# A change to a kernel

A Trainium2 kernel in raw Bass. Each change is traced through the code before it is run; then its result is given, and at the end why.

## The inputs

From the reference program:

~~~python
kernel_name = 'mk_conv_attn_hybrid_d2_conv_nchw128_r2_171883'
~~~

The reference program's inputs, by name, type and shape:

~~~text
x: float32 [4, 64, 32, 32]
L0_conv_wq: float32 [32, 64]
L0_conv_wk: float32 [32, 64]
L0_conv_wv: float32 [32, 64]
L0_conv_wo: float32 [64, 32]
L1_attn_Wq: float32 [64, 512]
L1_attn_Wk: float32 [64, 512]
L1_attn_Wv: float32 [64, 512]
L1_attn_Wo: float32 [512, 64]
L1_ffn_W: float32 [64, 64]
L1_ffn_V: float32 [64, 64]
L1_ffn_gamma: float32 [64]
L1_ffn_beta: float32 [64]
~~~

## The kernel

This version passes the check below. Parts that the changes do not touch are left out, as marked.

~~~python
import concourse.bass as bass
from concourse import mybir
from contextlib import ExitStack
B, C, N = 4, 64, 1024
MC = 32
H, D = 8, 64
P = 128
NT = N // P
CW = 512
NC = N // CW
TPC = CW // P
UNITS = B * H
PO = C + 1
ST_RING, MX_RING, P_RING, E_RING = 3, 2, 12, 6
REST_LAG = 3
KEYS_SLOT, KEYS_SLOT3 = 3, 9
LN1_SLOT = 8
LN3_SLOTS = (8, 9, 10)
LN_EPS = 1e-5
LAG = 5
HALF_SWEEPS = 4
FULL_SWEEPS = 7
RESIDUAL_LIMIT = 2.0 ** -21
K_IDENT, K_AVG, K_MASK_T, K_MASK_R, K_DIFF = 0, 128, 256, 384, 512
CONST_COLS = 640
NEG = -1e30
# ... lines 27 to 39 left out
        self.prep = sem(f"{tag}_prep_in_psum")
# ... lines 41 to 44 left out
class Phase:
    def __init__(self, causal, prep, dve_items):
        self.causal = causal
        self.items = []
# ... lines 49 to 53 left out
        self.last = [max(i for i, it in enumerate(self.items) if it[0] == c) for c in range(NC)]
# ... lines 55 to 62 left out
        self.prep = prep
        self.nprep = prep + len(self.maxes) + 1
        self.dve_items = sorted(dve_items)
        self.pool_items = [i for i in range(self.n) if i not in dve_items]
    def rest_wait(self, s, u, n):
        if n in self.dve_items:
            return s.rest_dve, u * len(self.dve_items) + self.dve_items.index(n) + 1
        return s.rest_pool, u * len(self.pool_items) + self.pool_items.index(n) + 1
    def back(self, u, n, k):
        return (u, n - k) if n >= k else (u - 1, n - k + self.n)
def build(nc, x_cm, x_tm, conv_w, conv_proj, w_q, w_k, w_v, w_o, ffn, gb, const, out):
    f32, f16, bf16, i32 = mybir.dt.float32, mybir.dt.float16, mybir.dt.bfloat16, mybir.dt.int32
    ALU, ACT, AX = mybir.AluOpType, mybir.ActivationFunctionType, mybir.AxisListType.X
    ds = bass.ds
    CONV = Phase(causal=False, prep=6, dve_items={1, 4, 7, 10, 13})
    ATTN = Phase(causal=True, prep=2, dve_items={2, 6, 10})
    SCALE = float(D) ** -0.5
    ctx = ExitStack()
    with ctx:
        def sb(name, shape, dt=f32):
            return ctx.enter_context(nc.sbuf_tensor(name, shape, dt))
        def sem(name):
            return ctx.enter_context(nc.semaphore(name))
        xc = sb("x_channels", [C, B * N])
        tok = sb("tokens", [P, NT * B * C])
        cw = sb("conv_weights", [C, 3 * P])
        cproj = sb("conv_projection", [P, PO])
        wq = sb("w_q", [C, H * D])
        wk = sb("w_k", [C, H * D])
        wv = sb("w_v", [C, H * D])
        wo = sb("w_o", [P, H // 2, C])
        ffn_w = sb("ffn_weights", [P, 2, P])
        gbt = sb("gamma_beta", [P, 2])
        cst = sb("constants", [P, CONST_COLS])
        ident16 = sb("identity_fp16", [P, P], f16)
        identbf = sb("identity_bf16", [P, P], bf16)
        masks = sb("causal_masks", [P, 2, P], bf16)
        wqT = sb("wq_pairs_T", [P, H // 2, P])
        wkT = sb("wk_pairs_T", [P, H // 2, P])
        wvT = sb("wv_pairs_T", [P, H // 2, P])
        a_hi = sb("qk_matrix_high", [P, H * P], f16)
        a_lo = sb("qk_matrix_low", [P, H * P], f16)
        proj = sb("attn_projection", [P, H * PO])
        cxs = sb("conv_keys", [P, B * N], f16)
# ... lines 107 to 122 left out
        mv = sb("ln_mean_var", [P, NT * B, 2])
        mv_one = sb("ln_mean_var_of_one_tile", [P, 2])
        rstd = sb("ln_rstd", [P, NT * B])
        var_eps = sb("ln_var_eps", [P, NT * B])
        nwt = sb("newton_scratch", [P, NT * B])
        xh = sb("ln_out", [P, NT * C])
        xh3 = sb("ln3_tokens", [P, NT * B * C])
        xh3T = sb("ln3_channels", [P, 2 * N])
        t2T = sb("tokens_channels", [P, 2 * N])
        wx = sb("wx", [P, 2 * N])
        wx16 = sb("wx_fp16", [P, 2 * N], f16)
        v16 = sb("v_fp16", [P, P], f16)
        y16 = [sb(f"y_fp16_{i}", [P, 2, N + 1], f16) for i in range(2)]
        y32 = [sb(f"y_{i}", [P, 2, N + 1]) for i in range(2)]
        zsw = sb("pre_activation", [P, 4, CW])
        bst = sb("bn_stats", [P, 4, 6])
        bmv = sb("bn_mean_var", [P, 2])
        bmc = sb("bn_mean", [P, 2])
        bwk = sb("bn_scratch", [P, 8])
        dmax = sb("last_step_max", [P, 2])
        flag = sb("not_solved", [1, 2], i32)
        zseq = sb("seq_pre_activation", [P, 2])
        diff = zsw[:].rearrange("p k c -> p (k c)")
        outt = xh3T
        banks = [ctx.enter_context(nc.psum_tensor(f"bank{i}", [P, CW], f32)) for i in range(8)]
        ST, MX, ZT, PJ = banks[0:3], banks[3:5], banks[5:7], banks[7]
        cs, as_ = Sems(sem, "conv"), Sems(sem, "attn")
        s_x = [sem(f"x_loaded_{b}") for b in range(B)]
        s_cw = sem("conv_weights_loaded")
        s_tok = sem("tokens_loaded")
        s_w = sem("attn_weights_loaded")
        s_cst = sem("constants_loaded")
        s_ffn = sem("ffn_loaded")
        s_init = sem("dve_constants_ready")
        s_pinit = sem("pool_constants_ready")
        s_wt = sem("transposed_weights_in_psum")
        s_wtc = sem("transposed_weights_copied")
        s_am = sem("qk_and_projection_matrices_in_psum")
        s_ahi = sem("qk_matrix_high_ready")
        s_amd = sem("attn_matrices_ready")
# ... lines 163 to 191 left out
        CHAIN = [0]
        def by_head(t, r):
            return t[:].rearrange("p (g r c) -> p g r c", r=2, c=P)[:, :, r, :]
        def link(ins):
            CHAIN[0] += 1
            ins.then_inc(s_chain, 1)
            nc.vector.wait_ge(s_chain, CHAIN[0])
        def pe_prep_wait(ph, s, u, k):
            g = u * ph.nprep + k
            if not isinstance(g, int) or g >= MX_RING:
                nc.tensor.wait_ge(s.prep_used, g - MX_RING + 1)
        def pe_bank(ph, par, k):
            return MX[(par * ph.nprep + k) % MX_RING]
        def pe_queries(ph, s, u, par, b, h, k):
            pe_prep_wait(ph, s, u, k)
            o = pe_bank(ph, par, k)
            r = xs[:, ds(b * N + k * CW, CW)]
            nc.tensor.matmul(o[:], a_hi[:, ds(h * P, P)], r, start=True, stop=False)
            nc.tensor.matmul(o[:], a_lo[:, ds(h * P, P)], r, start=False, stop=True).then_inc(s.prep, 1)
        def pe_conv_prep(ph, s, u, par, k):
            pe_prep_wait(ph, s, u, k)
            o = pe_bank(ph, par, k)
            if k < 4:
                w = cw[:, (k // 2) * P:(k // 2 + 1) * P]
                nc.tensor.matmul(o[:], w, xc[:, u * N + (k % 2) * CW:u * N + (k % 2 + 1) * CW],
                                 start=True, stop=True).then_inc(s.prep, 1)
            else:
                for t in range(TPC):
                    g = u * N + ((k - 4) * TPC + t) * P
                    last = nc.tensor.matmul(o[:, t * P:(t + 1) * P], xc[:, g:g + P], cw[:, 2 * P:3 * P],
                                            start=True, stop=True)
                last.then_inc(s.prep, 1)
        def pe_rowmax(ph, s, u, par, keys, b, i):
            t, part, k0, w, diag = ph.maxes[i]
            pe_prep_wait(ph, s, u, ph.prep + i)
            o = pe_bank(ph, par, ph.prep + i)
            if ph.causal:
                nc.tensor.wait_ge(s.cast, u * NC + t // TPC + 1)
            else:
                nc.tensor.wait_ge(s.prep_used, u * ph.nprep + 4)
            ins = nc.tensor.matmul(o[:, 0:w], q_hi[par][:, t * P:(t + 1) * P], keys[:, ds(b * N + k0, w)],
                                   start=True, stop=not diag)
            if diag:
                ins = nc.tensor.matmul(o[:, w - P:w], identbf[:], masks[:, 1, :], start=False, stop=True)
            ins.then_inc(s.prep, 1)
        def pe_max_transpose(ph, s, u, par):
            k = ph.nprep - 1
            pe_prep_wait(ph, s, u, k)
            nc.tensor.wait_ge(s.rowmax, u + 1)
            nc.tensor.transpose(pe_bank(ph, par, k)[0:NT, 0:P], m8[par][:], cst[:, K_IDENT:K_IDENT + P]) \
                .then_inc(s.prep, 1)
        def pe_scores(ph, s, u, par, keys, b, n, first_unit):
            c, j, off, diag = ph.items[n]
            g = u * ph.n + n
            if not (first_unit and n < ST_RING):
                nc.tensor.wait_ge(s.probs, g - ST_RING + 1)
            if n == 0:
                nc.tensor.wait_ge(s.maxrow, 16 * (u + 1))
                nc.tensor.wait_ge(s.prep_used, (u + 1) * ph.nprep)
            o = ST[n % ST_RING] if ph.n % ST_RING == 0 else ST[(par_base(ph, u) + n) % ST_RING]
            lhs = keys[:, ds(b * N + j * P, P)]
            lo, hi = c * CW + off, (c + 1) * CW
            nc.tensor.matmul(o[:, off:CW], lhs, q_hi[par][:, lo:hi], start=True, stop=False)
            ins = nc.tensor.matmul(o[:, off:CW], lhs, q_lo[par][:, lo:hi], start=False, stop=not diag)
            if diag:
                ins = nc.tensor.matmul(o[:, off:off + P], identbf[:], masks[:, 0, :], start=False, stop=True)
            ins.then_inc(s.scores, 1)
        def par_base(ph, u):
            return u * ph.n if isinstance(u, int) else 0
        def slot(ph, u, n, ring):
            return n % ring if ph.n % ring == 0 else (par_base(ph, u) + n) % ring
        def pe_values(ph, s, u, values, b, n, first_unit):
            c, j, off, _ = ph.items[n]
            if n == ph.first[c] and not first_unit:
                nc.tensor.wait_ge(s.zcopied, u * NC + c - 1)
            nc.tensor.wait_ge(s.probs, u * ph.n + n + 1)
            rs, rv = ph.rest_wait(s, u, n)
            nc.tensor.wait_ge(rs, rv)
            q = slot(ph, u, n, P_RING)
            lhs = values[:, ds((b * NT + j) * P, P)]
            nc.tensor.matmul(ZT[c][:, off:CW], lhs, p_hi[:, q, off:CW], start=(n == ph.first[c]), stop=False)
            nc.tensor.matmul(ZT[c][:, off:CW], lhs, p_lo[:, q, off:CW], start=False,
                             stop=(n == ph.last[c])).then_inc(s.values, 1)
        def pe_project(ph, s, u, pr, c, first_unit):
            nc.tensor.wait_ge(s.zcopied, u * NC + c + 1)
            if not (first_unit and c == 0):
                nc.tensor.wait_ge(s.scaled, u * NC + c)
            for t in range(TPC):
                last = nc.tensor.matmul(PJ[:, t * PO:(t + 1) * PO], zs[:, c, t * P:(t + 1) * P], pr,
                                        start=True, stop=True)
            last.then_inc(s.projected, 1)
        def value_slots(ph):
            return LAG
        def proj_slot(ph, c):
            return ph.last[c] + LAG + 3
        def pe_unit(ph, s, u, par, keys, values, b, pr, prev, nxt, first, keys_slot=None, keys_batch=None):
            for n in range(ph.n):
                if nxt is not None and n == 0:
# ... lines 290 to 308 left out
        def pe_drain(ph, s, u, values, b, pr):
            for n in range(ph.n, ph.n + LAG):
                pe_values(ph, s, u, values, b, n - LAG, False)
            pe_project(ph, s, u, pr, NC - 1, False)
        def a_slot_steps(ph, n):
            if ph.causal:
                table = {0: range(0, 2)}
                for i in range(6):
                    table[2 + i] = range(2 + 2 * i, 4 + 2 * i)
                table[9] = range(14, 15)
            else:
                table = {0: range(0, 2), 1: range(2, 4), 2: range(4, 6)}
                for i in range(8):
                    table[3 + i] = range(6 + 2 * i, 8 + 2 * i)
                table[12] = range(22, 23)
            return table.get(n, range(0))
        def half_of(steps, n, half):
            if n == 0:
                return [] if half else list(steps)
            return list(steps)[1:] if half else list(steps)[:1]
        def pe_a_step(ph, s, u, par, keys, b, h, k):
            if k < ph.prep:
                if ph.causal:
                    if h is not None:
                        pe_queries(ph, s, u, par, b, h, k)
                else:
                    pe_conv_prep(ph, s, u, par, k)
            elif k < ph.nprep - 1:
                pe_rowmax(ph, s, u, par, keys, b, k - ph.prep)
            else:
                pe_max_transpose(ph, s, u, par)
        def pr_of(h):
            return proj[:, ds(h * PO, PO)]
        def pe_attn_unit(u, par, last=False, first=False):
            b, h = u // H, u % H
            v = u + 1
            bn, hn = v // H, v % H
            nxt = None if last else (lambda n, half: [pe_a_step(ATTN, as_, v, 1 - par, xs, bn, hn, k)
                                                      for k in half_of(a_slot_steps(ATTN, n), n, half)])
            prev = None
            if not first:
                w = u - 1
                prev = (xt, w // H, pr_of(w % H), isinstance(w, int) and w == 0)
            pe_unit(ATTN, as_, u, par, xs, xt, b, pr_of(h), prev, nxt, first,
                    KEYS_SLOT3 if first else None, B - 1)
        def pe_xs_transposes(b):
            pe = nc.tensor
            pe.wait_ge(s_xt, b + 1)
            pe.wait_ge(cs.scaled, (b + 2) * NC - 1 if b < B - 2 else B * NC)
            if b:
                pe.wait_ge(s_xs, b)
            for t in range(NT):
                last = nc.tensor.transpose(PT16[:, t * P:(t + 1) * P], xt[:, (b * NT + t) * P:(b * NT + t + 1) * P],
                                           ident16[:])
            last.then_inc(s_xtp, 1)
        PT16 = PJ[:].bitcast(f16)
        tok3 = tok[:].rearrange("p (t m) -> p t m", t=NT)
        @block.tensor
        def _(pe):
            pe.wait_ge(s_cw, 32)
            for b in range(B):
                pe.wait_ge(s_x[b], 16)
                if b == 0:
                    for k in range(CONV.prep):
                        pe_a_step(CONV, cs, 0, 0, cxs, 0, None, k)
                    for k in range(CONV.prep, CONV.prep + 4):
                        pe_a_step(CONV, cs, 0, 0, cxs, 0, None, k)
                    pe.wait_ge(s_cst, 16)
                    pe.wait_ge(s_w, 64)
                    for i, w in enumerate((wq, wk, wv)):
                        for p in range(H // 2):
                            last = nc.tensor.matmul(banks[i][:, p * P:(p + 1) * P], w[:, p * P:(p + 1) * P],
                                                    cst[0:C, K_DIFF:K_DIFF + P], start=True, stop=True)
                        last.then_inc(s_wt, 1)
                    for k in range(CONV.prep + 4, CONV.nprep - 1):
                        pe_a_step(CONV, cs, 0, 0, cxs, 0, None, k)
                    pe.wait_ge(s_wtc, 3)
                    for h in range(H):
                        r = C * (h % 2)
                        nc.tensor.matmul(banks[h % 2][:, (h // 2) * P:(h // 2 + 1) * P], wqT[r:r + C, h // 2, :],
                                         wkT[r:r + C, h // 2, :], start=True, stop=True)
                    for h in range(H):
                        r = C * (h % 2)
                        last = nc.tensor.matmul(banks[5 + h % 2][:, (h // 2) * C:(h // 2 + 1) * C],
                                                wvT[r:r + C, h // 2, :], wo[r:r + C, h // 2, :],
                                                start=True, stop=True)
                    last.then_inc(s_am, 1)
                    pe_a_step(CONV, cs, 0, 0, cxs, 0, None, CONV.nprep - 1)
            pe.wait_ge(s_init, 1)
            pe.wait_ge(s_amd, 1)
            for u in range(B):
                if u < B - 1:
                    def nxt(n, half, v=u + 1):
                        for k in half_of(a_slot_steps(CONV, n), n, half):
                            pe_a_step(CONV, cs, v, v % 2, cxs, v, None, k)
                else:
                    def nxt(n, half):
                        for k in half_of(a_slot_steps(ATTN, n), n, half):
                            pe_a_step(ATTN, as_, 0, 0, xs, 0, 0, k)
# ... lines 408 to 417 left out
            pe_drain(ATTN, as_, UNITS - 1, xt, B - 1, pr_of(H - 1))
            pe.wait_ge(as_.added, UNITS * NC)
            def transposes(src, k):
                for t in range(TPC):
                    g = ((k % 2) * TPC + t) * B * C + (k // 2) * P
                    last = nc.tensor.transpose(banks[4 + k][:, t * P:(t + 1) * P], src[:, g:g + P],
                                               cst[:, K_IDENT:K_IDENT + P])
                return last
            for k in range(4):
                pe.wait_ge(s_l3, k + 1)
                transposes(xh3, k).then_inc(s_tr, 1)
            pe.wait_ge(s_ffn, 32)
            for k in range(4):
                pe.wait_ge(s_trc, k + 1)
                nc.tensor.matmul(banks[k][:], ffn_w[:, 0, :], xh3T[:, k * CW:(k + 1) * CW],
                                 start=True, stop=True).then_inc(s_wxp, 1)
            for k in range(2, 4):
                transposes(tok, k).then_inc(s_tr, 1)
            pe.wait_ge(s_bn1, 1)
            nc.tensor.matmul(banks[4][:, 0:1], cst[:, K_AVG:K_AVG + P], bmv[:, 0:1],
                             start=True, stop=True).then_inc(s_bn2, 1)
            pe.wait_ge(s_bn3, 1)
            nc.tensor.matmul(banks[5][:, 0:1], cst[:, K_AVG:K_AVG + P], bwk[:, 2:3],
                             start=True, stop=True).then_inc(s_bn4, 1)
            pe.wait_ge(s_bn5, 1)
            for k in range(2):
                transposes(tok, k).then_inc(s_tr, 1)
            pe.wait_ge(s_wx16, 1)
            for w in range(HALF_SWEEPS):
                for k in range(4):
                    pe.wait_ge(s_y, 4 * w + k + 1)
                    yp = y16[w % 2][:, k // 2, (k % 2) * CW:(k % 2) * CW + CW]
                    nc.tensor.matmul(banks[k][:], ident16[:], wx16[:, k * CW:(k + 1) * CW], start=True, stop=False)
                    nc.tensor.matmul(banks[k][:], v16[:], yp, start=False, stop=True).then_inc(s_v, 1)
            for w in range(FULL_SWEEPS):
                for k in range(4):
                    pe.wait_ge(s_y, 4 * (HALF_SWEEPS + w) + k + 1)
                    yp = y32[w % 2][:, k // 2, (k % 2) * CW:(k % 2) * CW + CW]
                    nc.tensor.matmul(banks[k][:], ffn_w[:, 1, :], yp, start=True, stop=True).then_inc(s_v, 1)
            pe.wait_ge(s_dm, 1)
            pe.wait_ge(s_trd, 4)
            nc.tensor.transpose(banks[4][0:1, 0:P], dmax[:, 0:1], cst[:, K_IDENT:K_IDENT + P]).then_inc(s_dmt, 1)
            pe.wait_ge(s_flag, 1)
            f = pe.value_load(flag[0:1, 0:1], min_val=0, max_val=1)
            yl = y32[FULL_SWEEPS % 2]
# ... lines 463 to 480 left out
        def act_cast(ph, s, u, par, k):
            nc.scalar.wait_ge(s.prep, u * ph.nprep + k + 1)
            src = MX[(par * ph.nprep + k) % MX_RING]
            if ph.causal:
                dst = q_hi[par][:, k * CW:(k + 1) * CW]
            elif k < 2:
                dst = cxs[:, u * N + k * CW:u * N + (k + 1) * CW]
            elif k < 4:
                dst = q_hi[par][:, (k - 2) * CW:(k - 1) * CW]
            else:
                dst = cxt[:, (u * NT + (k - 4) * TPC) * P:(u * NT + (k - 3) * TPC) * P]
            nc.scalar.activation(dst, src[:], ACT.Copy).then_inc(s.cast, 1)
        def act_zcopy(ph, s, u, c, first_unit):
            nc.scalar.wait_ge(s.values, u * ph.n + ph.last[c] + 1)
            nc.scalar.activation(zs[:, c, :], ZT[c][:], ACT.Copy).then_inc(s.zcopied, 1)
        def zslot(ph, c):
            return ph.last[c] + LAG - 1
        def act_xs_copy(b):
            nc.scalar.wait_ge(s_xtp, b + 1)
            nc.scalar.activation(xs[:, b * N:(b + 1) * N], PT16, ACT.Copy).then_inc(s_xs, 1)
        def act_unit(ph, s, u, par, first, prev_first, has_prev, nxt, scale, keys_slot=None, keys_batch=None,
                     first_attn=False):
            for n in range(ph.n):
                if nxt:
                    for k in a_slot_steps(ph, n):
                        if k < ph.prep:
                            act_cast(ph, s, u + 1, 1 - par, k)
                if first_attn:
                    for k in a_slot_steps(ATTN, n):
                        if k < ATTN.prep:
                            act_cast(ATTN, as_, 0, 0, k)
                act_item(ph, s, u, n, first, scale)
                if n == keys_slot:
                    act_xs_copy(keys_batch)
                for c in range(NC):
                    if n == zslot(ph, c):
                        act_zcopy(ph, s, u, c, first)
                    if has_prev and n == zslot(ph, c) - ph.n:
                        act_zcopy(ph, s, u - 1, c, prev_first)
        @block.scalar
        def _(act):
            act.dma_start(cst[:], const).then_inc(s_cst, 16)
            act.dma_start(tok[:], x_tm).then_inc(s_tok, 16)
            for i, (t, src) in enumerate(((wq, w_q), (wk, w_k), (wv, w_v))):
                act.dma_start(t[:], src).then_inc(s_w, 16)
            act.dma_start(wo[:], w_o.rearrange("(g p) c -> p g c", p=P)).then_inc(s_w, 16)
            for k in range(CONV.prep):
                act_cast(CONV, cs, 0, 0, k)
            for t, bk in ((wqT, 0), (wkT, 1), (wvT, 2)):
                act.wait_ge(s_wt, bk + 1)
                nc.scalar.activation(t[:].rearrange("p g c -> p (g c)"), banks[bk][:], ACT.Copy).then_inc(s_wtc, 1)
            act.wait_ge(s_am, 1)
            for r in range(2):
                nc.scalar.activation(by_head(a_hi, r), banks[r][:].rearrange("p (g c) -> p g c", c=P), ACT.Copy)
                ins = nc.scalar.activation(proj[:].rearrange("p (g r c) -> p g r c", r=2, c=PO)[:, :, r, 0:C],
                                           banks[5 + r][:, 0:H // 2 * C].rearrange("p (g c) -> p g c", c=C), ACT.Copy)
            ins.then_inc(s_ahi, 1)
            for u in range(B):
                act_unit(CONV, cs, u, u % 2, u == 0, u == 1, u > 0, u < B - 1, 1.0,
                         KEYS_SLOT if u >= 2 else None, u - 2, first_attn=u == B - 1)
            act_zcopy(CONV, cs, B - 1, NC - 1, False)
            act_xs_copy(2)
            act.wait_ge(cs.values, B * CONV.n)
            act_unit(ATTN, as_, 0, 0, True, False, False, True, SCALE, KEYS_SLOT3, B - 1)
            with act.Fori(0, (UNITS - 2) // 2) as i:
# ... lines 546 to 549 left out
            for k in range(4):
                act.wait_ge(s_tr, 1 + k)
                nc.scalar.activation(xh3T[:, k * CW:(k + 1) * CW], banks[4 + k][:], ACT.Copy).then_inc(s_trc, 1)
            act.wait_ge(s_bn5, 1)
            act.wait_ge(s_wxp, 4)
# ... lines 555 to 558 left out
            for k in range(4):
                nc.scalar.activation(y16[0][:, k // 2, 1 + (k % 2) * CW:1 + (k % 2) * CW + CW],
                                     wx[:, k * CW:(k + 1) * CW], ACT.Sigmoid).then_inc(s_y, 1)
            for w in range(HALF_SWEEPS):
                dst = y16[(w + 1) % 2] if w < HALF_SWEEPS - 1 else y32[0]
                for k in range(4):
# ... lines 565 to 567 left out
                    nc.scalar.activation(dst[:, k // 2, 1 + (k % 2) * CW:1 + (k % 2) * CW + CW],
                                         banks[k][:], ACT.Sigmoid).then_inc(s_y, 1)
            for w in range(FULL_SWEEPS):
                dst = y32[(w + 1) % 2]
                for k in range(4):
                    act.wait_ge(s_z, 4 * w + k + 1)
                    nc.scalar.activation(dst[:, k // 2, 1 + (k % 2) * CW:1 + (k % 2) * CW + CW],
                                         zsw[:, k, :], ACT.Sigmoid).then_inc(s_y, 1)
            act.wait_ge(s_flag, 1)
            f = act.value_load(flag[0:1, 0:1], min_val=0, max_val=1)
            yl = y32[FULL_SWEEPS % 2]
            with act.If(f > 0):
                with act.Fori(0, N) as t:
                    act.wait_ge(s_sz, t + 1)
                    nc.scalar.activation(yl[:, :, ds(t + 1, 1)].rearrange("p a b -> p (a b)"), zseq[:],
                                         ACT.Sigmoid).then_inc(s_sy, 1)
        def rest_item(eng, ph, s, u, n, first_unit):
            off = ph.items[n][2]
            g = u * ph.n + n
            eng.wait_ge(s.probs, g + 1)
            if not (first_unit and n < P_RING):
                eng.wait_ge(s.values, g - P_RING + 1)
            e, q = slot(ph, u, n, E_RING), slot(ph, u, n, P_RING)
            rs, _ = ph.rest_wait(s, u, n)
            eng.tensor_tensor(out=p_lo[:, q, off:CW], in0=e32[:, e, off:CW], in1=p_hi[:, q, off:CW],
                              op=ALU.subtract).then_inc(rs, 1)
        def dve_a_step(ph, s, u, par, k):
            dve = nc.vector
            src = MX[(par * ph.nprep + k) % MX_RING]
            dve.wait_ge(s.prep, u * ph.nprep + k + 1)
            mxs = (amx if ph.causal else cmx)[par]
            if k < ph.prep:
                dve.wait_ge(s.cast, u * ph.prep + k + 1)
                if ph.causal:
                    a = q_hi[par][:, k * CW:(k + 1) * CW]
                    nc.vector.tensor_tensor(out=q_lo[par][:, k * CW:(k + 1) * CW], in0=src[:], in1=a,
                                            op=ALU.subtract).then_inc(s.prep_used, 1)
                elif k < 2:
                    a = cxs[64:96, u * N + k * CW:u * N + (k + 1) * CW]
                    nc.vector.memset(cxs[0:1, u * N + k * CW:u * N + (k + 1) * CW], 1.0)
                    nc.vector.tensor_tensor(out=a, in0=src[64:96, :], in1=a, op=ALU.subtract).then_inc(s.prep_used, 1)
                elif k < 4:
                    a = q_hi[par][:, (k - 2) * CW:(k - 1) * CW]
                    nc.vector.tensor_tensor(out=q_lo[par][:, (k - 2) * CW:(k - 1) * CW], in0=src[:], in1=a,
                                            op=ALU.subtract).then_inc(s.prep_used, 1)
                else:
                    g = (u * NT + (k - 4) * TPC) * P
                    a = cxt[:, g:g + CW].rearrange("p (t c) -> p t c", t=TPC)
                    nc.vector.memset(a[:, :, 0:1], 1.0)
                    nc.vector.tensor_tensor(out=a[:, :, 64:96], in0=src[:].rearrange("p (t c) -> p t c", t=TPC)[:, :, 64:96],
                                            in1=a[:, :, 64:96], op=ALU.subtract).then_inc(s.prep_used, 1)
            elif k < ph.nprep - 1:
                t, part, k0, w, diag = ph.maxes[k - ph.prep]
                nc.vector.reduce_max(mxs[:, t, part:part + 1], src[:, 0:w], AX).then_inc(s.prep_used, 1)
            else:
                nc.vector.tensor_scalar(mrow[par][:], src[0:NT, 0:P], -1.0, None, ALU.mult).then_inc(s.prep_used, 1)
        def dve_rowmax(ph, s, u, par):
            mxs = (amx if ph.causal else cmx)[par]
            nc.vector.wait_ge(s.prep_used, (u + 1) * ph.nprep - 1)
            nc.vector.reduce_max(m8[par][:], mxs[:], AX).then_inc(s.rowmax, 1)
        def dve_scale(ph, s, u, c, first_unit):
            dve = nc.vector
            dve.wait_ge(s.projected, u * NC + c + 1)
            pj = PJ[:, 0:TPC * PO].rearrange("p (t c) -> p t c", c=PO)
            nc.vector.reciprocal(rden[:, c, :], pj[:, :, C:PO].rearrange("p t c -> p (t c)")).then_inc(s.recip, 1)
            if not first_unit:
                dve.wait_ge(s.added, u * NC + c - 1)
            dve.wait_ge(s.recip, u * NC + c + 1)
            nc.vector.tensor_tensor(out=scaled[:, c, :, :], in0=pj[:, :, 0:C],
                                    in1=rden[:, c, :].unsqueeze(2).to_broadcast([P, TPC, C]),
                                    op=ALU.mult).then_inc(s.scaled, 1)
        def pool_add(ph, s, u, b, c, first_unit):
            nc.gpsimd.wait_ge(s.scaled, u * NC + c + 1)
            if not (first_unit and c == 0):
                nc.gpsimd.wait_ge(s.added, u * NC + c)
            dst = tok3[:, c * TPC:(c + 1) * TPC, ds(b * C, C)]
            nc.gpsimd.tensor_tensor(out=dst, in0=scaled[:, c, :, :], in1=dst, op=ALU.add).then_inc(s.added, 1)
        def dve_drain(ph, s, u, b):
            for n in range(ph.n - REST_LAG, ph.n):
                if n in ph.dve_items:
                    rest_item(nc.vector, ph, s, u, n, False)
            dve_scale(ph, s, u, NC - 1, False)
        def rowmax_slot(ph):
            return 7 if ph.causal else 10
        def add_slot(ph, c):
            return ph.last[c] + LAG + 3
        def dve_unit(ph, s, u, par, b, bprev, first, prev_first, has_prev, nxt, ln1=None, first_attn=False):
# ... lines 655 to 680 left out
        def dve_rsqrt(r, v, w, n):
            link(nc.vector.tensor_scalar(r.bitcast(i32), v.bitcast(i32), -0.5, 1597463007.0, ALU.mult, ALU.add))
            for _ in range(3):
                link(nc.vector.tensor_tensor(out=w, in0=r, in1=v, op=ALU.mult))
                link(nc.vector.scalar_tensor_tensor(out=w, in0=w, scalar=-0.5, in1=r, op0=ALU.mult, op1=ALU.mult))
                link(nc.vector.scalar_tensor_tensor(out=r, in0=w, scalar=1.5, in1=r, op0=ALU.add, op1=ALU.mult))
        LN_STEPS = 6
        def dve_ln1(b, step):
            x3 = xh[:].rearrange("p (t c) -> p t c", c=C)
            v3 = xt[:, b * NT * P:(b + 1) * NT * P].rearrange("p (t c) -> p t c", c=P)
            if step == 0:
                nc.vector.wait_ge(cs.added, (b + 1) * NC)
                for t in range(NT):
                    ins = nc.vector.bn_stats(stats[:, t, :], tok[:, (t * B + b) * C:(t * B + b + 1) * C])
# ... lines 695 to 709 left out
            else:
                link(nc.vector.tensor_tensor(out=v3[:, :, C:P], in0=x3, in1=v3[:, :, 0:C], op=ALU.subtract))
                nc.vector.memset(v3[:, :, 0:1], 1.0)
                nc.vector.memset(v3[:, :, C:C + 1], 0.0).then_inc(s_xt, 1)
        def dve_ln3_stats(u, part):
            b, t = (u // H + B - 1) % B, u % NT
            if part == 0:
                if not (isinstance(u, int) and u == 0):
                    nc.vector.wait_ge(as_.added, u * NC)
                nc.vector.bn_stats(stats[:, 0, :], tok[:, ds(t * (B * C) + b * C, C)]).then_inc(s_ln3, 1)
            elif part == 1:
                nc.vector.bn_aggr(mv_one[:], stats[:, 0, :]).then_inc(s_ln3, 1)
            else:
                nc.vector.wait_ge(s_ln3, 3 * u + 2)
                nc.vector.tensor_copy(mv[:, ds(t * B + b, 1), :].rearrange("p a c -> p (a c)"),
                                      mv_one[:]).then_inc(s_ln3, 1)
        @block.vector
        def _(dve):
            dve.wait_ge(s_cst, 16)
            nc.vector.tensor_copy(ident16[:], cst[:, K_IDENT:K_IDENT + P])
            nc.vector.tensor_copy(identbf[:], cst[:, K_IDENT:K_IDENT + P])
            nc.vector.tensor_copy(masks[:].rearrange("p a c -> p (a c)"), cst[:, K_MASK_T:K_MASK_T + 2 * P]) \
                .then_inc(s_init, 1)
            for i in range(2):
                nc.vector.memset(amx[i][:], -3e38)
                nc.vector.memset(y16[i][:, :, 0:1], 0.0)
                nc.vector.memset(y32[i][:, :, 0:1], 0.0)
            pj3 = proj[:].rearrange("p (h c) -> p h c", c=PO)
            link(nc.vector.memset(pj3[:, :, C:PO], 0.0))
            link(nc.vector.memset(pj3[0:1, :, C:PO], 1.0))
            dve.wait_ge(s_tok, 16)
            for k in range(CONV.nprep):
                if k == CONV.nprep - 1:
                    dve_rowmax(CONV, cs, 0, 0)
                dve_a_step(CONV, cs, 0, 0, k)
            dve.wait_ge(s_ahi, 1)
            for r in range(2):
                ins = nc.vector.tensor_tensor(out=by_head(a_lo, r), in0=banks[r][:].rearrange("p (g c) -> p g c", c=P),
                                              in1=by_head(a_hi, r), op=ALU.subtract)
            ins.then_inc(s_amd, 1)
            for u in range(B):
                dve_unit(CONV, cs, u, u % 2, u, u - 1, u == 0, u == 1, u > 0, u < B - 1,
                         ln1=(u - 1, LN1_SLOT) if u else None, first_attn=u == B - 1)
            dve_drain(CONV, cs, B - 1, B - 1)
            dve_unit(ATTN, as_, 0, 0, 0, 0, True, False, False, True, ln1=(B - 1, 1))
            with dve.Fori(0, (UNITS - 2) // 2) as i:
                dve_unit(ATTN, as_, 1 + 2 * i, 1, (1 + 2 * i) // H, (2 * i) // H, False, True, True, True)
# ... lines 757 to 769 left out
            for k in range(4):
                for t in range((k % 2) * TPC, (k % 2 + 1) * TPC):
                    for b in range(2 * (k // 2), 2 * (k // 2) + 2):
                        g = t * B + b
                        ins = nc.vector.tensor_scalar(xh3[:, g * C:(g + 1) * C], tok[:, g * C:(g + 1) * C],
                                                      mv[:, g, 0:1], rstd[:, g:g + 1], ALU.subtract, ALU.mult)
                ins.then_inc(s_l3, 1)
            dve.wait_ge(s_ffn, 32)
            nc.vector.tensor_copy(v16[:], ffn_w[:, 1, :])
# ... lines 779 to 795 left out
            nc.vector.tensor_tensor(out=bwk[:, 6:7], in0=gbt[:, 1:2], in1=bwk[:, 7:8],
                                    op=ALU.subtract).then_inc(s_bn5, 1)
            dve.wait_ge(s_wx, 4)
            nc.vector.tensor_copy(wx16[:], wx[:]).then_inc(s_wx16, 1)
            for i, k in enumerate((2, 3, 0, 1)):
                dve.wait_ge(s_tr, 5 + i)
                nc.vector.tensor_copy(t2T[:, k * CW:(k + 1) * CW], banks[4 + k][:]).then_inc(s_trd, 1)
            for w in range(FULL_SWEEPS):
                for k in range(4):
# ... lines 805 to 816 left out
            link(nc.vector.reduce_max(dmax[0:1, 1:2], banks[4][0:1, 0:P], AX))
            nc.vector.tensor_scalar(flag[0:1, 0:1], dmax[0:1, 1:2], RESIDUAL_LIMIT, None, ALU.is_gt).then_inc(s_flag, 1)
            dve.wait_ge(s_flag, 1)
            f = dve.value_load(flag[0:1, 0:1], min_val=0, max_val=1)
            with dve.If(f > 0):
                nc.vector.memset(diff[:, 0:1], 0.0).then_inc(s_sy, 1)
                wx2 = wx[:].rearrange("p (a n) -> p a n", a=2)
                with dve.Fori(0, N) as t:
# ... lines 825 to 833 left out
        def pool_unit(ph, s, u, b, bprev, first, prev_first, has_prev):
            for n in range(ph.n):
                if n in ph.pool_items:
                    rest_item(nc.gpsimd, ph, s, u, n, first)
                for c in range(NC):
                    if n == add_slot(ph, c):
                        pool_add(ph, s, u, b, c, first)
                    if has_prev and n == add_slot(ph, c) - ph.n:
                        pool_add(ph, s, u - 1, bprev, c, prev_first)
        @block.gpsimd
        def _(pool):
            pool.wait_ge(s_tok, 16)
            for u in range(B):
                pool_unit(CONV, cs, u, u, u - 1, u == 0, u == 1, u > 0)
            pool_add(CONV, cs, B - 1, B - 1, NC - 1, False)
            pool.wait_ge(cs.added, B * NC)
            pool_unit(ATTN, as_, 0, 0, 0, True, False, False)
            with pool.Fori(0, (UNITS - 2) // 2) as i:
                pool_unit(ATTN, as_, 1 + 2 * i, (1 + 2 * i) // H, (2 * i) // H, False, True, True)
                pool_unit(ATTN, as_, 2 + 2 * i, (2 + 2 * i) // H, (1 + 2 * i) // H, False, False, True)
            pool_unit(ATTN, as_, UNITS - 1, B - 1, B - 1, False, False, True)
            pool_add(ATTN, as_, UNITS - 1, B - 1, NC - 1, False)
        def sp_maxrow(ph, s, u, par):
            nc.sync.wait_ge(s.prep_used, (u + 1) * ph.nprep)
            nc.sync.dma_start(q_hi[par][0:1, :], mrow[par][:]).then_inc(s.maxrow, 16)
        @block.sync
        def _(sp):
            sp.dma_start(cw[:], conv_w).then_inc(s_cw, 16)
            for b in range(B):
                sp.dma_start(xc[:, b * N:(b + 1) * N], x_cm[b]).then_inc(s_x[b], 16)
            sp.dma_start(cproj[:], conv_proj).then_inc(s_cw, 16)
            sp.dma_start(ffn_w[:], ffn).then_inc(s_ffn, 16)
            sp.dma_start(gbt[:], gb).then_inc(s_ffn, 16)
            for u in range(B):
                sp_maxrow(CONV, cs, u, u % 2)
            sp_maxrow(ATTN, as_, 0, 0)
            with sp.Fori(0, (UNITS - 2) // 2) as i:
                sp_maxrow(ATTN, as_, 1 + 2 * i, 1)
                sp_maxrow(ATTN, as_, 2 + 2 * i, 0)
            sp_maxrow(ATTN, as_, UNITS - 1, 1)
            for a in range(2):
                sp.wait_ge(s_out, a + 1)
                sp.dma_start(out[a * P:(a + 1) * P, :], outt[:, a * N:(a + 1) * N]).then_inc(s_store, 16)
            sp.wait_ge(s_store, 32)
def kernel(x, L0_conv_wq, L0_conv_wk, L0_conv_wv, L0_conv_wo, L1_attn_Wq, L1_attn_Wk, L1_attn_Wv, L1_attn_Wo,
           L1_ffn_W, L1_ffn_V, L1_ffn_gamma, L1_ffn_beta):
    import numpy as np
    import concourse.bacc as bacc
    from concourse.bass_utils import run_bass_kernel_spmd as run
    x = np.asarray(x)
    f = x.dtype
    x_cm = np.ascontiguousarray(x.reshape(B, C, N))
    x_tm = np.ascontiguousarray(x_cm.reshape(B, C, NT, P).transpose(3, 2, 0, 1).reshape(P, NT * B * C))
    conv_w = np.zeros((C, 3, P), f)
    for i, w in enumerate((L0_conv_wq, L0_conv_wk, L0_conv_wv)):
        conv_w[:, i, MC:2 * MC] = conv_w[:, i, 2 * MC:3 * MC] = np.asarray(w).T
    conv_proj = np.zeros((P, PO), f)
    conv_proj[MC:2 * MC, 0:C] = conv_proj[2 * MC:3 * MC, 0:C] = np.asarray(L0_conv_wo).T
    conv_proj[0, C] = 1.0
    ffn = np.zeros((P, 2, P), f)
    for i, w in enumerate((L1_ffn_W, L1_ffn_V)):
        ffn[0:C, i, 0:C] = ffn[C:P, i, C:P] = np.asarray(w).T
    gb = np.stack([np.tile(np.asarray(L1_ffn_gamma), 2), np.tile(np.asarray(L1_ffn_beta), 2)], axis=1)
    const = np.zeros((P, CONST_COLS), f)
    r, c = np.arange(P)[:, None], np.arange(P)[None, :]
    const[:, K_IDENT:K_IDENT + P] = r == c
    const[:, K_AVG:K_AVG + P] = np.where(r % C == c % C, 0.5, 0.0)
    const[:, K_MASK_T:K_MASK_T + P] = np.where(c < r, NEG, 0.0)
    const[:, K_MASK_R:K_MASK_R + P] = np.where(c > r, NEG, 0.0)
    const[:, K_DIFF:K_DIFF + P] = np.where(c % C == 0, 0.0, np.where(r == c % C, 1.0, np.where(r == 0, -1.0, 0.0)))
    arrays = dict(x_cm=x_cm, x_tm=x_tm, conv_w=conv_w.reshape(C, 3 * P), conv_proj=conv_proj,
                  w_q=np.asarray(L1_attn_Wq), w_k=np.asarray(L1_attn_Wk), w_v=np.asarray(L1_attn_Wv),
                  w_o=np.asarray(L1_attn_Wo), ffn=ffn, gb=gb, const=const)
    arrays = {k: np.ascontiguousarray(v) for k, v in arrays.items()}
    nc = bacc.Bacc("TRN2", target_bir_lowering=False, num_devices=1)
    aps = {k: nc.dram_tensor(f"in_{k}", v.shape, mybir.dt.from_np(v.dtype), kind="ExternalInput").ap()
           for k, v in arrays.items()}
    out = nc.dram_tensor("out", (B * C, N), mybir.dt.float32, kind="ExternalOutput").ap()
    build(nc, out=out, **aps)
    res = run(nc, [{f"in_{k}": v for k, v in arrays.items()}], core_ids=[0])
    return res.results[0]["out"].reshape(x.shape)
~~~

## The check

Each version is built for the chip and then run in the instruction-level simulator with its race detector on. The run must end, and the outputs must be finite and agree with the reference within bounds. A version can fail by a data race, a semaphore race, a deadlock, NaN or inf, wrong values, a read of memory that it has not written, or a refusal by the build. The simulator fills memory that was never written with NaN and refuses most reads of bytes that still belong to an earlier tile. The race detector takes semaphore waits and drains, with what follows from them, as order. Queue order serves between TensorE's matmuls and transposes, except in the row-tile case below; on another engine it does not order a compute instruction's write after an earlier compute instruction's read, whatever the distance. It also counts as data races, when nothing orders them, two engines on one PSUM bank and 32-partition quadrant, reads included; two matmuls from different row tiles of one tiling mode into one bank and quadrant; and two Pool instructions in which different Q7 cores both read or both write the same 16 partitions, the cores being counted from each operand's start partition. A wait on an engine's compute instruction covers its earlier compute instructions. Most reads of SBUF or PSUM bytes last written under another tensor's name are refused, padding included.

## Change 1, to the kernel above

~~~diff
--- before.py
+++ after.py
@@ -83,9 +83,12 @@
             return ctx.enter_context(nc.sbuf_tensor(name, shape, dt))
         def sem(name):
             return ctx.enter_context(nc.semaphore(name))
-        xc = sb("x_channels", [C, B * N])
+        xc = sb("x_channels", [P, B * N])
+        x16 = sb("x_split", [P, B * N], f16)
         tok = sb("tokens", [P, NT * B * C])
-        cw = sb("conv_weights", [C, 3 * P])
+        cw = sb("conv_weights", [P, 3 * P])
+        cw_hi = sb("conv_weights_high", [P, 3 * P], f16)
+        cw_lo = sb("conv_weights_low", [P, 3 * P], f16)
         cproj = sb("conv_projection", [P, PO])
         wq = sb("w_q", [C, H * D])
         wk = sb("w_k", [C, H * D])
@@ -129,12 +132,12 @@
         xh3 = sb("ln3_tokens", [P, NT * B * C])
         xh3T = sb("ln3_channels", [P, 2 * N])
         t2T = sb("tokens_channels", [P, 2 * N])
-        wx = sb("wx", [P, 2 * N])
+        wx = xc[:, 2 * N:4 * N]
         wx16 = sb("wx_fp16", [P, 2 * N], f16)
         v16 = sb("v_fp16", [P, P], f16)
         y16 = [sb(f"y_fp16_{i}", [P, 2, N + 1], f16) for i in range(2)]
         y32 = [sb(f"y_{i}", [P, 2, N + 1]) for i in range(2)]
-        zsw = sb("pre_activation", [P, 4, CW])
+        zsw = xc[:, 0:2 * N].rearrange("p (k c) -> p k c", k=4)
         bst = sb("bn_stats", [P, 4, 6])
         bmv = sb("bn_mean_var", [P, 2])
         bmc = sb("bn_mean", [P, 2])
@@ -142,13 +145,17 @@
         dmax = sb("last_step_max", [P, 2])
         flag = sb("not_solved", [1, 2], i32)
         zseq = sb("seq_pre_activation", [P, 2])
-        diff = zsw[:].rearrange("p k c -> p (k c)")
+        diff = zsw.rearrange("p k c -> p (k c)")
         outt = xh3T
         banks = [ctx.enter_context(nc.psum_tensor(f"bank{i}", [P, CW], f32)) for i in range(8)]
         ST, MX, ZT, PJ = banks[0:3], banks[3:5], banks[5:7], banks[7]
         cs, as_ = Sems(sem, "conv"), Sems(sem, "attn")
         s_x = [sem(f"x_loaded_{b}") for b in range(B)]
         s_cw = sem("conv_weights_loaded")
+        s_cproj = sem("conv_projection_loaded")
+        s_cws = sem("conv_weights_split")
+        s_xh = sem("x_high_parts_by_pool")
+        s_x16 = sem("x_split_ready")
         s_tok = sem("tokens_loaded")
         s_w = sem("attn_weights_loaded")
         s_cst = sem("constants_loaded")
@@ -210,16 +217,22 @@
             nc.tensor.matmul(o[:], a_lo[:, ds(h * P, P)], r, start=False, stop=True).then_inc(s.prep, 1)
         def pe_conv_prep(ph, s, u, par, k):
             pe_prep_wait(ph, s, u, k)
+            if k == 0:
+                nc.tensor.wait_ge(s_x16, u + 1)
             o = pe_bank(ph, par, k)
+            def product(dst, stationary, moving):
+                for part, (st, mo) in enumerate(zip(stationary, moving)):
+                    ins = nc.tensor.matmul(dst, st, mo, start=part == 0, stop=part == 1)
+                return ins
             if k < 4:
-                w = cw[:, (k // 2) * P:(k // 2 + 1) * P]
-                nc.tensor.matmul(o[:], w, xc[:, u * N + (k % 2) * CW:u * N + (k % 2 + 1) * CW],
-                                 start=True, stop=True).then_inc(s.prep, 1)
+                cols = slice((k // 2) * P, (k // 2 + 1) * P)
+                xk = x16[:, u * N + (k % 2) * CW:u * N + (k % 2 + 1) * CW]
+                product(o[:], (cw_hi[:, cols], cw_lo[:, cols]), (xk, xk)).then_inc(s.prep, 1)
             else:
                 for t in range(TPC):
                     g = u * N + ((k - 4) * TPC + t) * P
-                    last = nc.tensor.matmul(o[:, t * P:(t + 1) * P], xc[:, g:g + P], cw[:, 2 * P:3 * P],
-                                            start=True, stop=True)
+                    last = product(o[:, t * P:(t + 1) * P], (x16[:, g:g + P],) * 2,
+                                   (cw_hi[:, 2 * P:3 * P], cw_lo[:, 2 * P:3 * P]))
                 last.then_inc(s.prep, 1)
         def pe_rowmax(ph, s, u, par, keys, b, i):
             t, part, k0, w, diag = ph.maxes[i]
@@ -243,6 +256,8 @@
         def pe_scores(ph, s, u, par, keys, b, n, first_unit):
             c, j, off, diag = ph.items[n]
             g = u * ph.n + n
+            if first_unit and not ph.causal and n == 2:
+                nc.tensor.wait_ge(s_ahi, 1)
             if not (first_unit and n < ST_RING):
                 nc.tensor.wait_ge(s.probs, g - ST_RING + 1)
             if n == 0:
@@ -262,6 +277,8 @@
             return n % ring if ph.n % ring == 0 else (par_base(ph, u) + n) % ring
         def pe_values(ph, s, u, values, b, n, first_unit):
             c, j, off, _ = ph.items[n]
+            if first_unit and not ph.causal and n == 0:
+                nc.tensor.wait_ge(s_amd, 1)
             if n == ph.first[c] and not first_unit:
                 nc.tensor.wait_ge(s.zcopied, u * NC + c - 1)
             nc.tensor.wait_ge(s.probs, u * ph.n + n + 1)
@@ -365,37 +382,32 @@
         tok3 = tok[:].rearrange("p (t m) -> p t m", t=NT)
         @block.tensor
         def _(pe):
-            pe.wait_ge(s_cw, 32)
-            for b in range(B):
-                pe.wait_ge(s_x[b], 16)
-                if b == 0:
-                    for k in range(CONV.prep):
-                        pe_a_step(CONV, cs, 0, 0, cxs, 0, None, k)
-                    for k in range(CONV.prep, CONV.prep + 4):
-                        pe_a_step(CONV, cs, 0, 0, cxs, 0, None, k)
-                    pe.wait_ge(s_cst, 16)
-                    pe.wait_ge(s_w, 64)
-                    for i, w in enumerate((wq, wk, wv)):
-                        for p in range(H // 2):
-                            last = nc.tensor.matmul(banks[i][:, p * P:(p + 1) * P], w[:, p * P:(p + 1) * P],
-                                                    cst[0:C, K_DIFF:K_DIFF + P], start=True, stop=True)
-                        last.then_inc(s_wt, 1)
-                    for k in range(CONV.prep + 4, CONV.nprep - 1):
-                        pe_a_step(CONV, cs, 0, 0, cxs, 0, None, k)
-                    pe.wait_ge(s_wtc, 3)
-                    for h in range(H):
-                        r = C * (h % 2)
-                        nc.tensor.matmul(banks[h % 2][:, (h // 2) * P:(h // 2 + 1) * P], wqT[r:r + C, h // 2, :],
-                                         wkT[r:r + C, h // 2, :], start=True, stop=True)
-                    for h in range(H):
-                        r = C * (h % 2)
-                        last = nc.tensor.matmul(banks[5 + h % 2][:, (h // 2) * C:(h // 2 + 1) * C],
-                                                wvT[r:r + C, h // 2, :], wo[r:r + C, h // 2, :],
-                                                start=True, stop=True)
-                    last.then_inc(s_am, 1)
-                    pe_a_step(CONV, cs, 0, 0, cxs, 0, None, CONV.nprep - 1)
+            pe.wait_ge(s_cws, 1)
+            pe.wait_ge(s_x16, 1)
+            for k in range(CONV.prep + 4):
+                pe_a_step(CONV, cs, 0, 0, cxs, 0, None, k)
+            pe.wait_ge(s_cst, 16)
+            pe.wait_ge(s_w, 64)
+            for i, w in enumerate((wq, wk, wv)):
+                for p in range(H // 2):
+                    last = nc.tensor.matmul(banks[i][:, p * P:(p + 1) * P], w[:, p * P:(p + 1) * P],
+                                            cst[0:C, K_DIFF:K_DIFF + P], start=True, stop=True)
+                last.then_inc(s_wt, 1)
+            for k in range(CONV.prep + 4, CONV.nprep):
+                pe_a_step(CONV, cs, 0, 0, cxs, 0, None, k)
+            pe.wait_ge(s_wtc, 3)
+            for h in range(H):
+                r = C * (h % 2)
+                nc.tensor.matmul(banks[5 + h % 2][:, (h // 2) * P:(h // 2 + 1) * P], wqT[r:r + C, h // 2, :],
+                                 wkT[r:r + C, h // 2, :], start=True, stop=True)
+            for h in range(H):
+                r = C * (h % 2)
+                last = nc.tensor.matmul(banks[(7, 2)[h % 2]][:, (h // 2) * C:(h // 2 + 1) * C],
+                                        wvT[r:r + C, h // 2, :], wo[r:r + C, h // 2, :],
+                                        start=True, stop=True)
+            last.then_inc(s_am, 1)
             pe.wait_ge(s_init, 1)
-            pe.wait_ge(s_amd, 1)
+            pe.wait_ge(s_cproj, 16)
             for u in range(B):
                 if u < B - 1:
                     def nxt(n, half, v=u + 1):
@@ -531,9 +543,9 @@
                 nc.scalar.activation(t[:].rearrange("p g c -> p (g c)"), banks[bk][:], ACT.Copy).then_inc(s_wtc, 1)
             act.wait_ge(s_am, 1)
             for r in range(2):
-                nc.scalar.activation(by_head(a_hi, r), banks[r][:].rearrange("p (g c) -> p g c", c=P), ACT.Copy)
+                nc.scalar.activation(by_head(a_hi, r), banks[5 + r][:].rearrange("p (g c) -> p g c", c=P), ACT.Copy)
                 ins = nc.scalar.activation(proj[:].rearrange("p (g r c) -> p g r c", r=2, c=PO)[:, :, r, 0:C],
-                                           banks[5 + r][:, 0:H // 2 * C].rearrange("p (g c) -> p g c", c=C), ACT.Copy)
+                                           banks[(7, 2)[r]][:, 0:H // 2 * C].rearrange("p (g c) -> p g c", c=C), ACT.Copy)
             ins.then_inc(s_ahi, 1)
             for u in range(B):
                 act_unit(CONV, cs, u, u % 2, u == 0, u == 1, u > 0, u < B - 1, 1.0,
@@ -725,6 +737,13 @@
                                       mv_one[:]).then_inc(s_ln3, 1)
         @block.vector
         def _(dve):
+            dve.wait_ge(s_cw, 16)
+            link(nc.vector.tensor_copy(cw_hi[:], cw[:]))
+            nc.vector.tensor_tensor(out=cw_lo[:], in0=cw[:], in1=cw_hi[:], op=ALU.subtract).then_inc(s_cws, 1)
+            dve.wait_ge(s_x[0], 32)
+            link(nc.vector.tensor_copy(x16[:, 0:N], xc[:, 0:N]))
+            nc.vector.tensor_tensor(out=x16[C:P, 0:N], in0=xc[C:P, 0:N], in1=x16[C:P, 0:N],
+                                    op=ALU.subtract).then_inc(s_x16, 1)
             dve.wait_ge(s_cst, 16)
             nc.vector.tensor_copy(ident16[:], cst[:, K_IDENT:K_IDENT + P])
             nc.vector.tensor_copy(identbf[:], cst[:, K_IDENT:K_IDENT + P])
@@ -744,7 +763,7 @@
                 dve_a_step(CONV, cs, 0, 0, k)
             dve.wait_ge(s_ahi, 1)
             for r in range(2):
-                ins = nc.vector.tensor_tensor(out=by_head(a_lo, r), in0=banks[r][:].rearrange("p (g c) -> p g c", c=P),
+                ins = nc.vector.tensor_tensor(out=by_head(a_lo, r), in0=banks[5 + r][:].rearrange("p (g c) -> p g c", c=P),
                                               in1=by_head(a_hi, r), op=ALU.subtract)
             ins.then_inc(s_amd, 1)
             for u in range(B):
@@ -842,6 +861,14 @@
                         pool_add(ph, s, u - 1, bprev, c, prev_first)
         @block.gpsimd
         def _(pool):
+            for b in range(1, B):
+                pool.wait_ge(s_x[b], 32)
+                pool.wait_ge(s_x16, b)
+                nc.gpsimd.tensor_copy(x16[:, b * N:(b + 1) * N], xc[:, b * N:(b + 1) * N]).then_inc(s_xh, 1)
+                pool.wait_ge(s_xh, b)
+                nc.gpsimd.tensor_tensor(out=x16[C:P, b * N:(b + 1) * N], in0=xc[C:P, b * N:(b + 1) * N],
+                                        in1=x16[C:P, b * N:(b + 1) * N], op=ALU.subtract).then_inc(s_x16, 1)
+            pool.wait_ge(s_x16, B)
             pool.wait_ge(s_tok, 16)
             for u in range(B):
                 pool_unit(CONV, cs, u, u, u - 1, u == 0, u == 1, u > 0)
@@ -860,8 +887,9 @@
         def _(sp):
             sp.dma_start(cw[:], conv_w).then_inc(s_cw, 16)
             for b in range(B):
-                sp.dma_start(xc[:, b * N:(b + 1) * N], x_cm[b]).then_inc(s_x[b], 16)
-            sp.dma_start(cproj[:], conv_proj).then_inc(s_cw, 16)
+                for r in range(2):
+                    sp.dma_start(xc[r * C:(r + 1) * C, b * N:(b + 1) * N], x_cm[b]).then_inc(s_x[b], 16)
+            sp.dma_start(cproj[:], conv_proj).then_inc(s_cproj, 16)
             sp.dma_start(ffn_w[:], ffn).then_inc(s_ffn, 16)
             sp.dma_start(gbt[:], gb).then_inc(s_ffn, 16)
             for u in range(B):
@@ -884,9 +912,9 @@
     f = x.dtype
     x_cm = np.ascontiguousarray(x.reshape(B, C, N))
     x_tm = np.ascontiguousarray(x_cm.reshape(B, C, NT, P).transpose(3, 2, 0, 1).reshape(P, NT * B * C))
-    conv_w = np.zeros((C, 3, P), f)
+    conv_w = np.zeros((P, 3, P), f)
     for i, w in enumerate((L0_conv_wq, L0_conv_wk, L0_conv_wv)):
-        conv_w[:, i, MC:2 * MC] = conv_w[:, i, 2 * MC:3 * MC] = np.asarray(w).T
+        conv_w[:, i, MC:2 * MC] = conv_w[:, i, 2 * MC:3 * MC] = np.tile(np.asarray(w).T, (2, 1))
     conv_proj = np.zeros((P, PO), f)
     conv_proj[MC:2 * MC, 0:C] = conv_proj[2 * MC:3 * MC, 0:C] = np.asarray(L0_conv_wo).T
     conv_proj[0, C] = 1.0
@@ -901,7 +929,7 @@
     const[:, K_MASK_T:K_MASK_T + P] = np.where(c < r, NEG, 0.0)
     const[:, K_MASK_R:K_MASK_R + P] = np.where(c > r, NEG, 0.0)
     const[:, K_DIFF:K_DIFF + P] = np.where(c % C == 0, 0.0, np.where(r == c % C, 1.0, np.where(r == 0, -1.0, 0.0)))
-    arrays = dict(x_cm=x_cm, x_tm=x_tm, conv_w=conv_w.reshape(C, 3 * P), conv_proj=conv_proj,
+    arrays = dict(x_cm=x_cm, x_tm=x_tm, conv_w=conv_w.reshape(P, 3 * P), conv_proj=conv_proj,
                   w_q=np.asarray(L1_attn_Wq), w_k=np.asarray(L1_attn_Wk), w_v=np.asarray(L1_attn_Wv),
                   w_o=np.asarray(L1_attn_Wo), ffn=ffn, gb=gb, const=const)
     arrays = {k: np.ascontiguousarray(v) for k, v in arrays.items()}
~~~

### Trace

1. The hunks in order.
 - Buffers: `xc` goes from [C, 4096] to [P, 4096]; new `x16` [P, 4096] f16; `cw` becomes [P, 384]; new `cw_hi`, `cw_lo` f16.
 - `wx` and `zsw` become views of `xc` (columns 2048–4095 and 0–2047); `diff` follows.
 - New semaphores `s_cproj`, `s_cws`, `s_xh`, `s_x16`.
 - `pe_conv_prep`: two f16 matmuls per product, and a wait on `s_x16` at k = 0.
 - `pe_scores` waits on `s_ahi` at n = 2, `pe_values` on `s_amd` at n = 0, both in conv unit 0.
 - PE preamble: waits on `s_cw`, `s_x[b]`, `s_amd` go; the max transpose moves up; QK products go to banks 5/6, projection products to 7/2.
 - ACT and DVE read those new banks.
 - DVE preamble splits the weights and batch 0; Pool splits batches 1–3.
 - SP loads each x batch twice; `cproj` gets its own semaphore. The host doubles `conv_w`.

2. Space and views. `x16` adds 8192 bytes per partition and the split weights 1536; `wx` and `zsw` remove 16384. `xc` and `cw` keep their per-partition size, since a short tensor reserves its bytes on all partitions. Growth is negative. `zsw` is 2048 columns split as 4 × 512, so `zsw[:, k, :]` is contiguous, and `wx[:, k * CW:(k + 1) * CW]` with k = 3 ends at 2048 of 2048 columns.

3. Is the arithmetic of `product` right? `x16` rows 0–63 hold fp16(x), rows 64–127 hold x − fp16(x). `np.tile(np.asarray(w).T, (2, 1))` gives (128, 32), the same weight on both halves. Contracting 128 rows against `cw_hi` gives hi·(xhi + xlo), and `cw_lo` adds lo·(xhi + xlo). All four terms appear. For k ≥ 4 the stationary is `x16[:, g:g + P]` and the moving operands are the two weight parts, again all four. Two fp16 parts keep about 22 bits, with small parts touching fp16 subnormals at an absolute step near 6e-8. The loss is of fp32 rounding order for ordinary inputs.

4. PSUM flags. For k ≥ 4 four 128-column groups share one bank; `start=part == 0` clears the bits of the whole bank. Group t = 0 is finished before t = 1 starts, and part 1 of each group finds its own columns set. The Trainium skill's PSUM page says only bits are cleared, not data, so finished groups survive.

5. Who fills `x16` before PE reads? Batch 0: DVE waits `s_x[0]` ≥ 32, which two DMAs of 16 make up, links the copy (waiting on `s_chain`), then subtracts in place on partitions 64–127 and increments `s_x16` to 1. PE waits `s_cws` ≥ 1 and `s_x16` ≥ 1. `cw_lo` follows the linked `cw_hi`, so `s_cws` covers both. The vector inputs of the subtraction both start at partition 64, so the two-quadrant hang does not arise.

6. Can increments of `s_x16` from DVE and Pool be confused? Pool b = 1: `pool.wait_ge(s_x16, b)` needs 1, which only DVE can supply. Its subtraction makes 2. b = 2 waits for 2, makes 3; b = 3 waits for 3, makes 4. Each increment follows the preceding one, so every value has one origin. PE waits u + 1 at k = 0 of unit u: 2, 3, 4. No ambiguity.

7. Do Pool cores overlap? The copy uses core 4 for partitions 64–79, while the subtraction starts at 64 and counts core 0 there. Both read `xc` and write `x16`. Between them stands `pool.wait_ge(s_xh, b)`. Between the subtraction and the next copy stands the `s_x16` wait (2 for b = 2, 3 for b = 3). Before `rest_item`, which starts at partition 0, stands `pool.wait_ge(s_x16, B)`. Every core change is behind a completion wait.

8. Bank 2 in the preamble. The wv transposition writes it from row tile 0 (K = 64), and odd heads now write it from rows 64–127. Is that a row-tile race? ACT copies bank 2 after `s_wt` ≥ 3, raising `s_wtc` to 3; PE passes `pe.wait_ge(s_wtc, 3)` first. Ordered by semaphore. Banks 5 and 7 take only even heads, 6 and 2 only odd heads, so each new bank has one row tile within the block.

9. Reuse of bank 2 by scores. CONV has 16 items (two query halves, eight key tiles), so `ST[(par_base + n) % 3]` with u = 0 gives banks 0, 1, 2 for n = 0, 1, 2. Banks 0 and 1 were last read by the weight copies, covered by `s_wtc`. n = 2 waits `s_ahi`, on ACT's last projection copy, which reads bank 2; it covers the earlier copies. The n = 3 and later scores have the usual `probs` wait.

10. Reuse of banks 5, 6 and 7. ACT reads 5/7 and then 6/2; DVE reads 5 and 6 after `s_ahi` and increments `s_amd` on the second subtraction. The first `pe_values` is n = 0 and waits `s_amd`. That covers both ZT banks, and through DVE's `s_ahi` wait also ACT's reading of bank 7. `pe_project` comes later. The body of `pe_unit` is partly left out; the printed drain uses `n - LAG`, and n = 0 is the first item of unit 0.

11. Deadlock. PE steps 0–9 need DVE prep, which needs `s_cst`, `s_tok` (DMAs issued first on ACT) and `s_cw`, `s_x[0]` (SP, with no wait in front). ACT casts 6, then waits `s_wt`; PE sends it after step 9. The moved max transpose, `CONV.nprep - 1`, needs `s.rowmax`, which DVE gives once the preceding maxima are done; DVE does not wait `s_ahi` before that. Then `s_wtc`, `s_am`, `s_ahi`, `s_amd` follow in that order, none waiting for scores. Pool finishes `x16` without any PE input. No cycle.

12. Removed waits. `s_cw` 32 covered `cproj` too; `pe.wait_ge(s_cproj, 16)` stands before the unit loop, so before any projection. The `s_x[b]` waits are replaced by `s_x16`. The early `s_amd` wait also protected `a_hi`, `a_lo`, `proj`; attention queries start in conv unit 3, after the unit 0 wait. Its cover of DVE's `proj` memsets survives, since those precede the `s_amd` increment.

13. Late writes to `xc` through `wx` and `zsw`. Can Pool's or DVE's read of x still be open? ACT's printed waits before the wx lines are `s_bn5` and `s_wxp` ≥ 4 from PE, and PE passed `s_x16` ≥ 4 in conv unit 3's prep. That covers Pool's reads, DVE's reads before count 1, and the DMAs. For `zsw`, DVE's writes come in the full sweeps and hang on PE's `s_v`, the same chain. The exact writer lines of both views are left out; the order rests on their position. Both regions now share one tensor name, and their columns are disjoint.

14. Weighing. No fault remains. The riskiest new access is the conv score into bank 2 and the first values into bank 5, closed by `nc.tensor.wait_ge(s_ahi, 1)` and `nc.tensor.wait_ge(s_amd, 1)`; next is Pool's half-partition subtraction, closed by `pool.wait_ge(s_xh, b)`. The forecast is a pass, with the left-out users of `wx` and `zsw` as the residual risk.

Verdict before the run: it passes the check (chance of passing: 86 in 100).

### Result

The version passed the check.

## Why change 1 passed

A near version failed with a data race:

~~~text
RaceCondition: Serialization hazard (Pool instruction with Q7 core 0 reading SBUF partitions 64-79 then Pool instruction with Q7 core 4 reading SBUF partitions 64-79): the earlier instruction is Pool instruction #7 and engine Pool is only synchronized with Pool instructions through #5 when the current instruction issues; two Q7 cores both reading, or both writing, the same 16 SBUF partitions at the same time can corrupt data and hang the Pool engine (seen on trn2 hardware). Make the Pool engine wait for the earlier instruction's completion before it issues the current one.
Earlier instruction:
[cut]
~~~

From that version to this one:

~~~diff
--- before.py
+++ after.py
@@ -864,10 +864,10 @@
             for b in range(1, B):
                 pool.wait_ge(s_x[b], 32)
+                pool.wait_ge(s_x16, b)
                 nc.gpsimd.tensor_copy(x16[:, b * N:(b + 1) * N], xc[:, b * N:(b + 1) * N]).then_inc(s_xh, 1)
                 pool.wait_ge(s_xh, b)
-                if b == 1:
-                    pool.wait_ge(s_x16, 1)
                 nc.gpsimd.tensor_tensor(out=x16[C:P, b * N:(b + 1) * N], in0=xc[C:P, b * N:(b + 1) * N],
                                         in1=x16[C:P, b * N:(b + 1) * N], op=ALU.subtract).then_inc(s_x16, 1)
+            pool.wait_ge(s_x16, B)
             pool.wait_ge(s_tok, 16)
             for u in range(B):
~~~

The easiest place to break is Pool's alternation of start partitions. `nc.gpsimd.tensor_copy(x16[:, b * N:(b + 1) * N], ...)` starts at partition 0, so core 4 serves partitions 64–79. The subtraction on `x16[C:P, ...]` and `xc[C:P, ...]` starts at 64, so core 0 serves them.

The rule comes from the message and the stated check: two cores both reading, or both writing, the same 16 partitions need a completion wait or an explicit drain between the instructions. The Trainium skill's GPSIMD page agrees that consecutive Pool instructions are no barrier between cores.

In the passing version `pool.wait_ge(s_xh, b)` separates copy from subtraction, and `pool.wait_ge(s_x16, b)` now precedes each copy. For b = 2 and b = 3 it waits for the preceding subtraction. `pool.wait_ge(s_x16, B)` separates the last subtraction from `rest_item`, whose operands start at 0.

The near version waited on `s_x16` only inside `if b == 1`, after the copy. Nothing made Pool wait for a subtraction before the next copy; `pool.wait_ge(s_x[b], 32)` waits only for loads. The message's core 0 then core 4 on partitions 64–79 fits that order. The pair is likely a subtraction and the following copy; the last subtraction and the first `rest_item` fit the cores too, and the instructions are cut.

The trace in hindsight. The forecast was right. Step 7 decided it: it found core 4 against core 0 on partitions 64–79 and closed every change of start with a wait, 2 before the copy of b = 2, 3 before that of b = 3, and 4 before `rest_item`. The near version's failure shows that hazard to be real for the checker. Step 14 ranked it second, behind banks 2 and 5.

Step 10 leaned partly on the unseen body of `pe_unit`, and step 13 on unseen writers of `wx` and `zsw`. The pass settles both for the simulated run, as well as bank reuse in steps 8 to 10 and the absence of a cycle in step 11. It settles nothing about the chip, which was not run.

To carry over. When work moved to Pool alternates operands starting at partition 0 and at 64 over the same partitions, check for a completion wait or an explicit drain at every switch in both directions, including the loop's next trip and the first instruction after the loop.
